# A change to a kernel

A Trainium2 kernel in Tile for eight cores. Each change is traced through the code before it is run; then its result is given, and at the end why.

## The inputs

From the reference program:

~~~python
kernel_name = 'mk_seq_postln_d1_jaxref_r8_39c0b5'
~~~

The reference program's inputs, by name, type and shape, before any split over the cores:

~~~text
L0_attn_x: bfloat16 [1, 2048, 128]
L0_attn_W_dq: bfloat16 [64, 128]
L0_attn_W_uq: bfloat16 [128, 64]
L0_attn_W_dkv: bfloat16 [64, 128]
L0_attn_W_uk: bfloat16 [128, 64]
L0_attn_W_uv: bfloat16 [128, 64]
L0_attn_W_o: bfloat16 [128, 128]
L0_ffn_w_router: bfloat16 [128, 8]
L0_ffn_wi: bfloat16 [8, 128, 512]
L0_ffn_wo: bfloat16 [8, 512, 128]
~~~

## The kernel

This version passes the check below.

~~~python
from concourse import mybir
import concourse.bass as bass
F32 = mybir.dt.float32
BF = mybir.dt.bfloat16
F16 = mybir.dt.float16
I32 = mybir.dt.int32
U32 = mybir.dt.uint32
ALU = mybir.AluOpType
AF = mybir.ActivationFunctionType
AX = mybir.AxisListType
ET = mybir.EngineType
RG = [list(range(8))]
SCALE = 8.0 ** -0.5
EPS = 1e-5
CAP = 80.0
HEAD = 155.0
TOP = 212.0
SAFE = 1e-30
def input_shard_spec():
    return {"L0_attn_W_o": (("core_a", "core_b", "hbm"), None)}
def exchange(tc, o, i, **k):
    with tc.collective(replica_groups=RG, shared_outs=[o], sems=1) as cc:
        (r,) = cc.sems
        inc = cc.remote_dma_broadcast_einops(o, i, remote_sem=r, **k)
        cc.wait_inc(r, inc, acquire=[o])
def kernel(tc, ins, outs):
    nc = tc.nc
    with tc.sbuf_pool(name="const", bufs=1) as cp, tc.sbuf_pool(name="work", bufs=1) as wp, \
            tc.psum_pool(name="ps", bufs=1) as ps:
        with tc.manual_schedule(engines={ET.PE, ET.Activation, ET.DVE}):
            body(tc, nc, ins, outs[0], cp, wp, ps)
def body(tc, nc, ins, out, cp, wp, ps):
    x = ins["L0_attn_x"]
    V_, A_, T_, G_ = nc.vector, nc.scalar, nc.tensor, nc.gpsimd
    def sb(shape, dt, name):
        return cp.tile(shape, dt, name=name)
    def tmp(shape, dt, name, bufs=2):
        return wp.tile(shape, dt, name=name, tag=name, bufs=bufs)
    cnt = [0]
    def bank(i):
        return ps.tile([128, 512], F32, name=f"bank{i}", tag=f"bank{i}", bufs=1, offset=2048 * i)
    def pair():
        i = cnt[0] % 3
        cnt[0] += 1
        return i
    def stile():
        i = pair()
        return ps.tile([128, 2, 512], F32, name=f"pair{i}", tag=f"pair{i}", bufs=1, offset=4096 * i)
    def stwo():
        i = pair()
        return bank(2 * i), bank(2 * i + 1)
    def mtile():
        return bank(7)
    iop = sb([128, 1], I32, "iop")
    ioc = sb([128, 128], F32, "ioc")
    wuq = sb([128, 64], BF, "wuq")
    wuk = sb([128, 64], BF, "wuk")
    wuv = sb([128, 64], BF, "wuv")
    wdq = sb([64, 128], BF, "wdq")
    wdkv = sb([64, 128], BF, "wdkv")
    wo_s = sb([16, 128], BF, "wo_s")
    xt = sb([128, 2, 8, 128], BF, "xt")
    warm = sb([128, 128], BF, "warm")
    A_.preload_act_table_set("natural_log_exp_and_others")
    nc.sync.dma_start(out=wuq[:], in_=ins["L0_attn_W_uq"][:, :])
    nc.sync.dma_start(out=wuk[:], in_=ins["L0_attn_W_uk"][:, :])
    nc.sync.dma_start(out=wdq[:], in_=ins["L0_attn_W_dq"][:, :])
    nc.sync.dma_start(out=wdkv[:], in_=ins["L0_attn_W_dkv"][:, :])
    for hf in range(2):
        nc.sync.dma_start(out=xt[:, hf], in_=x[0, 1024 * hf:1024 * hf + 1024, :].rearrange("(p j) c -> p j c", j=8))
    V_.memset(warm[:], 0.5)
    G_.iota(iop[:], [[0, 1]], base=0, channel_multiplier=1)
    G_.iota(ioc[:], [[1, 128]], base=0, channel_multiplier=0, allow_small_or_imprecise_dtypes=True)
    G_.dma_start(out=wo_s[:], in_=ins["L0_attn_W_o"][:, :])
    G_.dma_start(out=wuv[:], in_=ins["L0_attn_W_uv"][:, :])
    pid_v = V_.partition_id()
    pid_g = G_.partition_id()
    pid_s = nc.sync.partition_id()
    iopf = sb([128, 1], F32, "iopf")
    V_.tensor_copy(iopf[:], iop[:])
    idf = sb([128, 128], F32, "idf")
    V_.tensor_scalar(idf[:], ioc[:], iopf[:, 0:1], None, ALU.is_equal)
    idb = sb([128, 128], BF, "idb")
    V_.tensor_copy(idb[:], idf[:])
    PH = sb([128, 4, 32], F16, "PH")
    PL = sb([128, 4, 32], F16, "PL")
    G_.memset(PH[:], 0.0)
    G_.memset(PL[:], 0.0)
    wdqs = sb([64, 16], F32, "wdqs")
    G_.tensor_copy(wdqs[:], wdq[:, bass.ds(pid_g * 16, 16)])
    wdkv32 = sb([64, 128], F32, "wdkv32")
    G_.tensor_copy(wdkv32[:], wdkv[:])
    CP = sb([128, 4, 4, 128], F16, "CP")
    G_.memset(CP[:, 2], 0.0)
    V = sb([128, 16, 2, 9], F32, "V")
    G_.memset(V[:, :, :, 8:9], 1.0)
    qmi = sb([128, 1], I32, "qmi")
    V_.tensor_single_scalar(qmi[:], iop[:], 31, ALU.bitwise_and)
    qm = sb([128, 1], F32, "qm")
    V_.tensor_copy(qm[:], qmi[:])
    row0 = sb([128, 1], F32, "row0")
    t0 = sb([128, 1], F32, "t0")
    t1 = sb([128, 1], F32, "t1")
    mnk = sb([128, 1], F32, "mnk")
    mnq = sb([128, 1], F32, "mnq")
    idh = sb([128, 128], F16, "idh")
    hkm = sb([128, 2, 128], F16, "hkm")
    hm = sb([128, 2], F32, "hm")
    hbi = sb([128, 1], I32, "hbi")
    hb = sb([128, 1], F32, "hb")
    WSC = bank(6)
    def keep_warm(n, cols=512, dst=None):
        for _ in range(n):
            T_.matmul((WSC if dst is None else dst)[:, 0:cols], warm[:],
                      warm[:].unsqueeze(1).to_broadcast([128, cols // 128, 128]), start=True, stop=True)
    keep_warm(5)
    keep_warm(1, 128)
    m = mtile()
    T_.matmul(m[0:64, 0:128], wuq[:], idb[:], start=True, stop=True)
    T_.matmul(m[0:64, 128:192], wuq[:], wuk[:], start=True, stop=True)
    keep_warm(2)
    U = sb([64, 64], F32, "U")
    V_.tensor_copy(U[:], m[0:64, 128:192])
    uqs = sb([64, 16], BF, "uqs")
    V_.tensor_copy(uqs[:], m[0:64, bass.ds(pid_v * 16, 16)])
    V_.tensor_single_scalar(row0[:], qm[:], 0.0, ALU.is_equal)
    V_.tensor_single_scalar(t0[:], qm[:], 9.0, ALU.is_ge)
    V_.tensor_single_scalar(t1[:], qm[:], 17.0, ALU.is_ge)
    V_.tensor_single_scalar(hbi[:], iop[:], 5, ALU.logical_shift_right)
    V_.tensor_single_scalar(mnq[:], t1[:], -1.0, ALU.mult)
    V_.tensor_sub(mnk[:], t1[:], t0[:])
    V_.tensor_copy(hb[:], hbi[:])
    w = mtile()
    T_.matmul(w[0:64, 64:80], U[:], wdqs[:], start=True, stop=True)
    T_.matmul(w[:, 0:16], wdq[:], uqs[:], start=True, stop=True)
    keep_warm(1)
    kv = sb([64, 16], F32, "kv")
    V_.tensor_copy(kv[:], w[0:64, 64:80])
    V_.tensor_add(mnk[:], mnk[:], row0[:])
    for h in range(2):
        V_.tensor_single_scalar(hm[:, h:h + 1], hb[:], float(h), ALU.is_equal)
    V_.tensor_copy(idh[:], idf[:])
    T_.matmul(w[:, 16:32], wdkv32[:], kv[:], start=True, stop=True)
    w4 = w[:, 0:32].rearrange("p (g d) -> p g d", g=4).unsqueeze(2).to_broadcast([128, 4, 3, 8])
    PH4 = PH[:, :, 1:25].rearrange("p g (a d) -> p g a d", a=3)
    PL4 = PL[:, :, 1:25].rearrange("p g (a d) -> p g a d", a=3)
    V_.tensor_copy(PH4, w4)
    V_.tensor_tensor(PL4, w4, PH4, ALU.subtract)
    xT = sb([128, 2048], BF, "xT")
    def transpose_x(g, dst):
        hf, lo = g // 2, 64 * (g % 2)
        sv = dst.rearrange("c (p j) -> c j p", j=8)
        for j in range(8):
            T_.matmul(sv[:, j, :], xt[lo:lo + 64, hf, j, :], idb[lo:lo + 64, lo:lo + 64], start=True, stop=True)
    QA = sb([128, 2048], F16, "QA")
    KA = sb([128, 2048], F16, "KA")
    WT = {0: PH, 1: PL}
    def project(dst, qk, G):
        cols = slice(512 * G, 512 * G + 512)
        for n in range(2):
            for par in range(2):
                T_.matmul(dst[64 * par:64 * par + 64, :],
                          WT[n][:, 2 * qk:2 * qk + 2, :].rearrange("p h c -> p (h c)"), xT[:, cols],
                          start=n == 0, stop=n == 1)
    kxs = []
    def norm_a(blocks, nv):
        for n_, blk in enumerate(blocks):
            T_.matmul(nv[:, 32 * n_:32 * n_ + 32], xT[:, 128 * blk:128 * blk + 128], PH[:, :, 1:9],
                      start=True, stop=True)
    def norm_b(sq, nb):
        n2 = sb([128, 4, nb], F32, f"n2{nb}")
        V_.reduce_sum(n2[:].rearrange("p g b -> p b g"), sq[:].rearrange("p (b g d) -> p b g d", b=nb, g=4), axis=AX.X)
        return n2
    def norm_c(n2, nb, nv):
        T_.matmul(nv[0:2 * nb, 384:512], n2[:, 2:4, :].rearrange("p h b -> p (h b)"), idf[:], start=True, stop=True)
        km = tmp([24, 1], F32, "km")
        V_.reduce_max(km[0:2 * nb], nv[0:2 * nb, 384:512], axis=AX.X)
        return km
    def norm_d(km, nb, nv):
        T_.matmul(nv[:, 0:2 * nb], km[0:2 * nb, 0:1].to_broadcast([2 * nb, 128]), idf[0:2 * nb, 0:2 * nb],
                  start=True, stop=True)
        kx = sb([128, 2], F32, f"kx{len(kxs)}")
        V_.reduce_max(kx[:], nv[:, 0:2 * nb].rearrange("p (h b) -> p h b", h=2), axis=AX.X)
        if kxs:
            V_.tensor_tensor(kx[:], kx[:], kxs[-1][:], ALU.max)
        kxs.append(kx)
    def norm_e(n2, nb):
        b9 = tmp([128, 12, 2], F32, "b9")
        V_.scalar_tensor_tensor(b9[:, 0:nb], n2[:, 0:2, :].rearrange("p h b -> p b h"), 9.05,
                                kxs[-1][:].unsqueeze(1).to_broadcast([128, nb, 2]), ALU.mult, ALU.mult)
        bi = tmp([128, 12, 2], I32, "bi")
        V_.tensor_single_scalar(bi[:, 0:nb], b9[:, 0:nb].bitcast(I32), 1, ALU.logical_shift_right)
        bs = sb([128, nb, 2], I32, f"bs{nb}")
        V_.tensor_single_scalar(bs[:], bi[:, 0:nb], 0x1FC00000, ALU.add)
        return bs
    def sample(G, hq, dst):
        for i in range(1 if G == 0 else 0, 4):
            T_.matmul(dst[:, 128 * i:128 * i + 128], hq[:, 128 * i:128 * i + 128], hkm[:, :, 0:64],
                      start=True, stop=True)
    def sample0(hq, dst):
        T_.matmul(dst[:, 0:256], hq[:, 0:128], hkm[:].rearrange("p h k -> p (h k)"), start=True, stop=True)
        for h in range(2):
            T_.matmul(dst[:, 128 * h:128 * h + 128], idb[:], negm[:], start=False, stop=True, skip_group_check=True)
    def ref_max(cm, dst, i0):
        V_.reduce_max(cm[:, i0:4].rearrange("p i h -> p (i h)"),
                      dst[:, 128 * i0:512].rearrange("p (i h k) -> p (i h) k", i=4 - i0, h=2), axis=AX.X)
    def ref_place(G, cm, bs, b0):
        i0 = 1 if G == 0 else 0
        cr = tmp([128, 4, 2], F32, "cr")
        V_.scalar_tensor_tensor(cr[:, i0:4], bs[:].bitcast(F32)[:, b0 + i0:b0 + 4, :], -3 * (TOP + HEAD), cm[:, i0:4],
                                ALU.add, ALU.max)
        if i0:
            V_.tensor_copy(cr[:, 0, :], cm[:, 0, :])
        V_.tensor_scalar(CP[:, G].rearrange("p i (a h z) -> p i a h z", a=2, h=2)[:, :, :, :, 0],
                         cr[:].unsqueeze(2).to_broadcast([128, 4, 2, 2]), -1.0 / 3, -HEAD, ALU.mult, ALU.add)
    def place_ref(G, dst):
        for i in range(4):
            T_.matmul(dst[:, 128 * i:128 * i + 128], CP[:, G, i, :], idh[:], start=False, stop=True,
                      skip_group_check=True)
    def low(dst, hi, mn, src):
        V_.scalar_tensor_tensor(dst, hi, mn[:, 0:1], src, ALU.mult, ALU.add)
    def hik(dst, src, act):
        if act:
            A_.activation(dst, src, AF.Identity, bias=row0[:, 0:1])
        else:
            V_.tensor_scalar(dst, src, row0[:, 0:1], None, ALU.add)
    def hiq(dst, src, act):
        if act:
            A_.activation(dst, src, AF.Copy)
        else:
            V_.tensor_copy(dst, src)
    def qc(G):
        return slice(512 * G, 512 * G + 512)
    WVh = sb([128, 16], F16, "WVh")
    WVl = sb([128, 16], F16, "WVl")
    woT = sb([128, 16], BF, "woT")
    kvv = sb([64, 16], F32, "kvv")
    def value_weights_a(m):
        T_.matmul(m[:, 0:16], wo_s[:], idb[0:16, 0:16], start=True, stop=True)
        A_.activation(woT[:], m[:, 0:16], AF.Copy)
    def value_weights_b(m):
        T_.matmul(m[0:64, 16:32], wuv[:], woT[:], start=True, stop=True)
        A_.activation(kvv[:], m[0:64, 16:32], AF.Copy)
    def value_weights_c(m):
        T_.matmul(m[:, 32:48], wdkv32[:], kvv[:], start=True, stop=True)
        A_.activation(WVh[:], m[:, 32:48], AF.Copy)
        V_.tensor_tensor(WVl[:], m[:, 32:48], WVh[:], ALU.subtract)
    negm = sb([128, 128], BF, "negm")
    negT = sb([128, 128], BF, "negT")
    hk0 = sb([128, 512], F16, "hk0")
    hk1 = sb([128, 512], F16, "hk1")
    hq2 = sb([128, 512], F16, "hq2")
    bk0, bq2, bx0, bx1, bx2, bx3 = bank(0), bank(1), bank(2), bank(3), bank(4), bank(5)
    nv = WSC
    transpose_x(0, bx0[:])
    A_.activation(xT[:, 0:512], bx0[:], AF.Copy)
    transpose_x(2, bx2[:])
    V_.tensor_copy(xT[:, 1024:1536], bx2[:])
    transpose_x(1, bx1[:])
    A_.activation(xT[:, 512:1024], bx1[:], AF.Copy)
    transpose_x(3, bx3[:])
    bw = mtile()
    value_weights_a(bw)
    project(bk0[:], 1, 0)
    for h in range(2):
        A_.activation(hkm[:, h, :], bk0[:, 0:128], AF.Copy, scale=hm[:, h:h + 1])
    value_weights_b(bw)
    project(bq2[:], 0, 2)
    hiq(hq2[:], bq2[:], False)
    norm_a(range(12), nv)
    sq = sb([128, 384], F32, "sq12")
    A_.activation(sq[:], nv[:, 0:384], AF.Square)
    n2 = norm_b(sq, 12)
    value_weights_c(bw)
    hik(hk0[:], bk0[:], True)
    ms = mtile()
    sample(2, hq2, ms[:])
    km = norm_c(n2, 12, nv)
    cm2 = tmp([128, 4, 2], F32, "cm")
    ref_max(cm2, ms, 0)
    bk1 = bank(2)
    project(bk1[:], 1, 1)
    norm_d(km, 12, nv)
    bs = norm_e(n2, 12)
    A_.activation(xT[:, 1536:2048], bx3[:], AF.Copy)
    hik(hk1[:], bk1[:], True)
    ref_place(2, cm2, bs, 8)
    keep_warm(2, dst=bank(4))
    low(KA[:, qc(0)], hk0[:], mnk, bk0[:])
    place_ref(2, bq2[:])
    low(QA[:, qc(2)], hq2[:], mnq, bq2[:])
    low(KA[:, qc(1)], hk1[:], mnk, bk1[:])
    sel = sb([128, 18], F32, "sel")
    mT = sb([128, 128], F32, "mT")
    W15 = sb([128, 15, 128], BF, "W15")
    Wp = sb([128, 8, 128], BF, "Wp")
    onesb = sb([128, 128], BF, "onesb")
    epst = sb([128, 1], F32, "epst")
    wr = sb([128, 8], BF, "wr")
    wr32 = sb([128, 8], F32, "wr32")
    wrc = sb([128, 8], F32, "wrc")
    cen = sb([128, 128], F32, "cen")
    xo = sb([128, 2, 128], BF, "xo")
    wi = sb([128, 8, 512], BF, "wi")
    wo = sb([128, 8, 4, 128], BF, "wo")
    nc.sync.dma_start(out=xo[:], in_=x[0, :, :].rearrange("(T p r) c -> p T r c", T=2, r=8)[:, :, bass.ds(pid_s, 1), :])
    nc.sync.dma_start(out=wr[:], in_=ins["L0_ffn_w_router"][:, :])
    for hh in range(2):
        nc.sync.dma_start(out=wi[:, 4 * hh:4 * hh + 4, :],
                          in_=ins["L0_ffn_wi"][4 * hh:4 * hh + 4].rearrange("e h f -> h e f"))
        nc.sync.dma_start(out=wo[:, 4 * hh:4 * hh + 4, :, :],
                          in_=ins["L0_ffn_wo"][4 * hh:4 * hh + 4].rearrange("e (p f) h -> p e f h", f=4))
    G_.memset(CP[:, 0:2], 0.0)
    G_.tensor_scalar(negm[:], ioc[:], iopf[:, 0:1], -1e30, ALU.is_gt, ALU.mult)
    G_.tensor_scalar(negT[:], ioc[:], iopf[:, 0:1], -1e30, ALU.is_lt, ALU.mult)
    G_.tensor_scalar(mT[:], ioc[:], iopf[:, 0:1], None, ALU.is_ge)
    G_.memset(CP[:, 3], 0.0)
    G_.memset(epst[:], EPS)
    strict = sb([128, 128], BF, "strict")
    G_.tensor_scalar(strict[:], ioc[:], iopf[:, 0:1], None, ALU.is_gt)
    G_.tensor_copy(W15[:, 0:8, :], strict[:].unsqueeze(1).to_broadcast([128, 8, 128]))
    incl = sb([128, 128], BF, "incl")
    G_.tensor_copy(incl[:], mT[:])
    G_.tensor_copy(W15[:, 8:15, :], incl[:].unsqueeze(1).to_broadcast([128, 7, 128]))
    G_.tensor_copy(Wp[:].rearrange("p s q -> p (s q)"),
                   W15[:].rearrange("p s q -> p (s q)")[:, bass.ds(pid_g * 128, 1024)])
    G_.memset(onesb[:], 1.0)
    G_.tensor_copy(wr32[:], wr[:])
    G_.tensor_single_scalar(cen[:], idf[:], 1.0 / 128, ALU.subtract)
    tgt = sb([128, 1], F32, "tgt")
    def consts():
        V_.tensor_scalar(hbi[:], iop[:], 5, 1, ALU.logical_shift_right, ALU.bitwise_and)
        V_.tensor_copy(hb[:], hbi[:])
        V_.scalar_tensor_tensor(tgt[:], hb[:], 9.0, qm[:], ALU.mult, ALU.add)
        V_.scalar_tensor_tensor(tgt[:], t0[:], -100.0, tgt[:], ALU.mult, ALU.add)
        V_.tensor_scalar(sel[:], ioc[:, 0:18], tgt[:, 0:1], None, ALU.is_equal)
    def router_const():
        m = mtile()
        T_.matmul(m[:, 0:8], cen[:], wr32[:], start=True, stop=True)
        V_.tensor_copy(wrc[:], m[:, 0:8])
    def values(b0, nb, m=None):
        m = mtile() if m is None else m
        for n_ in range(nb):
            blk = b0 + n_
            for n, W_ in enumerate((WVh, WVl)):
                T_.matmul(m[:, 16 * n_:16 * n_ + 16], xT[:, 128 * blk:128 * blk + 128], W_[:], start=n == 0, stop=n == 1)
        V_.tensor_copy(V[:, b0:b0 + nb, :, 0:8], m[:, 0:16 * nb].rearrange("p (b h d) -> p b h d", b=nb, h=2))
    st = {}
    def late_q(G):
        m = mtile()
        project(m[:], 0, G)
        q32 = tmp([128, 512], F32, "q32")
        V_.tensor_copy(q32[:], m[:])
        hq_ = tmp([128, 512], F16, "hql")
        G_.tensor_copy(hq_[:], q32[:])
        G_.tensor_tensor(QA[:, qc(G)], hq_[:], mnq[:, 0:1].to_broadcast([128, 512]), ALU.mult)
        qp = sb([128, 512], F16, f"qp{G}")
        G_.tensor_tensor(qp[:], QA[:, qc(G)], q32[:], ALU.add)
        st["hq%d" % G], st["qp%d" % G] = hq_, qp
    def late_place(G):
        m = mtile()
        for i in range(4):
            T_.matmul(m[:, 128 * i:128 * i + 128], CP[:, G, i, :], idh[:], start=True, stop=True)
        V_.tensor_tensor(QA[:, qc(G)], m[:], st["qp%d" % G][:], ALU.add)
    def late_k(G):
        m = mtile() if G == 3 else WSC
        hk_ = tmp([128, 512], F16, "hkl", 1)
        project(m[:], 1, G)
        hik(hk_[:], m[:], False)
        low(KA[:, qc(G)], hk_[:], mnk, m[:])
    def late_sample(G, b0):
        cm = tmp([128, 4, 2], F32, "cm")
        m = mtile()
        sample(G, st["hq%d" % G], m[:])
        ref_max(cm, m, 1 if G == 0 else 0)
        if G == 0:
            st["cm0"] = cm
        else:
            ref_place(G, cm, st["bs3"] if G == 3 else bs, b0)
    def group0_sample0():
        m = mtile()
        sample0(st["hq0"], m)
        cm = st["cm0"]
        V_.reduce_max(cm[:, 0, :], m[:, 0:256].rearrange("p (h k) -> p h k", h=2), axis=AX.X)
        ref_place(0, cm, bs, 0)
    def norm3_a():
        m = mtile()
        norm_a(range(12, 16), m[:])
        nqk = tmp([128, 128], F32, "nqk")
        V_.tensor_copy(nqk[:], m[:, 0:128])
        sq = sb([128, 128], F32, "sq4")
        G_.tensor_tensor(sq[:], nqk[:], nqk[:], ALU.mult)
        st["sq3"] = sq
    def norm3_c():
        st["n3"] = norm_b(st["sq3"], 4)
        st["km"] = norm_c(st["n3"], 4, mtile())
    def norm3_d():
        norm_d(st["km"], 4, mtile())
        st["bs3"] = norm_e(st["n3"], 4)
    st["yt"] = WSC
    def units(G):
        full = [[[(j, 0, 512, 0)], [(j + 1, 0, 512, 0)]] for j in range(0, 4 * G, 2)]
        return full + [[[(4 * G, 0, 512, 0)], [(4 * G + 1, 128, 384, 0)]],
                       [[(4 * G + 2, 256, 256, 0), (4 * G + 3, 384, 128, 256)]]]
    def scores(G, unit, exact=False):
        ts = [stile() for _ in unit]
        for t, tile_ in zip(ts, unit):
            for (j, off, wdt, col) in tile_:
                for h in range(2):
                    r = 32 * (2 * (j % 2) * (len(tile_) == 1) + h)
                    T_.matmul(t[:, h, col:col + wdt], KA[r:r + 32, 128 * j:128 * j + 128],
                              QA[r:r + 32, 512 * G + off:512 * G + off + wdt], start=True, stop=True)
                if (j == 0 and G == 0) or (exact and j >= 4 * G):
                    for h in range(2):
                        T_.matmul(t[:, h, col:col + 128], idb[:], negT[:], start=False, stop=True, skip_group_check=True)
        Ps = []
        for t, tile_ in zip(ts, unit):
            wtot = sum(c[2] for c in tile_)
            P = tmp([128, 2, 512], F32, "P", 9)
            A_.activation(P[:, :, 0:wtot], t[:, :, 0:wtot], AF.Exp, scale=SCALE)
            Ps.append(P)
        return Ps
    def mask(G, unit, Ps, last):
        for P, tile_ in zip(Ps, unit):
            for (j, off, wdt, col) in tile_:
                if j >= 4 * G and j > 0:
                    (V_ if last else G_).tensor_tensor(P[:, :, col:col + 128], P[:, :, col:col + 128],
                                                       mT[:].unsqueeze(1).to_broadcast([128, 2, 128]), ALU.mult)
    def pv(G, unit, Ps):
        yt = st["yt"]
        for P, tile_ in zip(Ps, unit):
            for (j, off, wdt, col) in tile_:
                for h in range(2):
                    r = 32 * (2 * (j % 2) + h)
                    T_.matmul(yt[r:r + 9, off:off + wdt], V[:, j, h, :], P[:, h, col:col + wdt],
                              start=j < 2, stop=j >= 4 * G + 2)
    Y = sb([128, 2, 8, 16], F32, "Y")
    def finish_a(G, last):
        ysb = tmp([128, 512], F32, "ysb")
        yt = st["yt"]
        if last:
            A_.activation(ysb[:], yt[:], AF.Copy)
        else:
            V_.tensor_copy(ysb[:], yt[:])
        if G == 1:
            V_.memset(yt[64:128, 0:128], 0.0)
        st["ysb"] = ysb
    okc = sb([128, 2], F32, "okc")
    def finish_b(G, exact=False):
        b = G % 2
        ysb = st["ysb"]
        m = mtile()
        mv = m[:, 0:144].rearrange("p (s c) -> p s c", s=8)
        yv = ysb[:].rearrange("p (t s) -> p s t", s=8)
        for a in range(2):
            for S in range(8):
                p0 = 64 * b + 32 * a
                T_.matmul(mv[p0:p0 + 32, S, :], yv[:, S, 32 * a:32 * a + 32], sel[:], start=True, stop=True)
        rng = slice(64 * b, 64 * b + 64)
        mvh = mv[rng].rearrange("p s (h c) -> p s h c", h=2)
        rec = tmp([128, 8, 2], F32, "rec")
        V_.reciprocal(rec[rng], mvh[:, :, :, 8])
        yn = tmp([128, 8, 16], F32, "yn")
        V_.tensor_tensor(yn[rng].rearrange("p s (h d) -> p s h d", h=2), mvh[:, :, :, 0:8],
                         rec[rng].unsqueeze(3).to_broadcast([64, 8, 2, 8]), ALU.mult)
        exchange(tc, Y[rng, G // 2], yn[rng], rearrange="R p S c -> S p R c")
        if not exact:
            ok = tmp([128, 8, 2], F32, "ok")
            V_.tensor_single_scalar(ok[rng], mvh[:, :, :, 8], SAFE, ALU.is_ge)
            V_.tensor_reduce(okc[rng, G // 2:G // 2 + 1], ok[rng].rearrange("p s h -> p (s h)"), axis=AX.X, op=ALU.min)
    def ln_stats(z, name):
        s6 = tmp([128, 6], F32, name + "s")
        V_.bn_stats(s6[:], z)
        mv = tmp([128, 2], F32, name + "m")
        V_.bn_aggr(mv[:], s6[:])
        lnv = tmp([128, 1], F32, name + "l")
        A_.activation(lnv[:], mv[:, 1:2], AF.Ln, bias=epst[:, 0:1])
        r = tmp([128, 1], F32, name + "r")
        A_.activation(r[:], lnv[:], AF.Exp, scale=-0.5)
        return mv, r
    def ln_apply(dst, z, mv, r):
        V_.tensor_scalar(dst, z, mv[:, 0:1], r[:, 0:1], ALU.subtract, ALU.mult)
    x1 = sb([128, 2, 128], F32, "x1")
    OUT = sb([128, 2, 128], BF, "OUT")
    ALLO = sb([128, 2, 8, 128], BF, "ALLO")
    mo = [dict(), dict()]
    def moe_z(T):
        z = tmp([128, 128], F32, "z")
        V_.tensor_add(z[:], Y[:, T].rearrange("p r c -> p (r c)"), xo[:, T, :])
        m = bank((7, 0)[T])
        T_.matmul(m[:, 0:128], z[:], idf[:], start=True, stop=True)
        mo[T].update(z=z, zm=m)
    def moe_zT(T):
        zT = tmp([128, 128], F32, "zT")
        V_.tensor_copy(zT[:], mo[T]["zm"][:, 0:128])
        m = bank((7, 1)[T])
        T_.matmul(m[:, 0:8], zT[:], wrc[:], start=True, stop=True)
        mo[T]["lgs"] = m
    def moe_route(T):
        lg = mo[T]["lgs"]
        mx = tmp([128, 8], F32, "mx")
        ix = tmp([128, 8], U32, "ix")
        V_.max_with_indices(mx[:], ix[:], lg[:, 0:8])
        ixf = tmp([128, 2], F32, "ixf")
        V_.tensor_copy(ixf[:], ix[:, 0:2])
        mk17 = tmp([128, 17], BF, "mk")
        mk = mk17[:, 0:16].rearrange("p (k e) -> p k e", k=2)
        V_.tensor_tensor(mk, ioc[:, 0:8].unsqueeze(1).to_broadcast([128, 2, 8]),
                         ixf[:].unsqueeze(2).to_broadcast([128, 2, 8]), ALU.is_equal)
        V_.tensor_tensor(mk17[:, 16:17], okc[:, 0:1], okc[:, T:T + 1], ALU.mult)
        MA = tmp([128, 8, 17], BF, "MA")
        exchange(tc, MA[:], mk17[:], repeat="R p c -> S p R c")
        mo[T]["lnm"], mo[T]["lnr"] = ln_stats(mo[T]["z"][:], "ln1")
        ln_apply(x1[:, T, :], mo[T]["z"][:], mo[T]["lnm"], mo[T]["lnr"])
        m = bank((7, 2)[T])
        T_.matmul(m[:, 0:128], x1[:, T, :], idf[:], start=True, stop=True)
        xTb = tmp([128, 128], BF, "xTb")
        if T == 1:
            A_.activation(xTb[:], m[:, 0:128], AF.Copy)
        else:
            V_.tensor_copy(xTb[:], m[:, 0:128])
        mo[T].update(MA=MA, mk=mk, mx=mx, xTb=xTb)
    def moe_gates(T):
        mx, mk, r = mo[T]["mx"], mo[T]["mk"], mo[T]["lnr"]
        nmx = tmp([128, 1], F32, "nmx")
        V_.tensor_scalar(nmx[:], mx[:, 0:1], r[:, 0:1], -1.0, ALU.mult, ALU.mult)
        ex = tmp([128, 8], F32, "ex")
        sm = tmp([128, 1], F32, "sm")
        A_.activation(ex[:], mx[:], AF.Exp, bias=nmx[:, 0:1], scale=r[:, 0:1], accum_out=sm[:])
        rs = tmp([128, 1], F32, "rs")
        V_.reciprocal(rs[:], sm[:])
        gt = tmp([128, 2], F32, "gt")
        V_.tensor_scalar(gt[:], ex[:, 0:2], rs[:, 0:1], None, ALU.mult)
        gm = tmp([128, 2, 8], F32, "gm")
        V_.tensor_tensor(gm[:], mk, gt[:].unsqueeze(2).to_broadcast([128, 2, 8]), ALU.mult)
        mo[T]["gm"] = gm
    bad = sb([1, 1], I32, "bad")
    def moe_pos(T):
        MA, gm = mo[T]["MA"], mo[T]["gm"]
        pos = mtile()
        for k in range(8):
            T_.matmul(pos[:, 0:16], Wp[:, k, :], MA[:, 7 - k, 0:16], start=k == 0, stop=False)
        for k in range(8):
            T_.matmul(pos[:, 8:16], onesb[:], MA[:, k, 0:8], start=False, stop=k == 7)
        if T == 1:
            for k in range(8):
                T_.matmul(pos[0:1, 16:17], onesb[:, 0:1], MA[:, k, 16:17], start=k == 0, stop=k == 7)
        cb2 = tmp([128, 16], F32, "cb2")
        V_.scalar_tensor_tensor(cb2[:], pos[:, 0:16], CAP, gm[:].rearrange("p k e -> p (k e)"), ALU.is_lt, ALU.mult)
        cb = tmp([128, 8], F32, "cb")
        V_.tensor_add(cb[:], cb2[:, 0:8], cb2[:, 8:16])
        mo[T]["cb"] = cb
        if T == 1:
            V_.tensor_scalar(bad[:], pos[0:1, 16:17], -1.0, 1024.0, ALU.mult, ALU.add)
    def ffn_in(T, e, hp, act):
        for f in range(4):
            T_.matmul(hp[:, 128 * f:128 * f + 128], wi[:, e, f::4], mo[T]["xTb"][:], start=True, stop=True)
        hT = tmp([128, 512], BF, "hT%d" % T, 6)
        if act:
            A_.activation(hT[:], hp, AF.Relu)
        else:
            V_.tensor_relu(hT[:], hp)
        mo[T]["h%d" % e] = hT
    def ffn_out(T, e, o):
        hT = mo[T]["h%d" % e]
        for f in range(4):
            T_.matmul(o, hT[:, 128 * f:128 * f + 128], wo[:, e, f, :], start=f == 0, stop=f == 3)
    def combine(T, e, o):
        if e == 0:
            mo[T]["acc"] = tmp([128, 128], F32, "acc")
        acc = mo[T]["acc"]
        V_.scalar_tensor_tensor(acc[:], o, mo[T]["cb"][:, e:e + 1], x1[:, T, :] if e == 0 else acc[:], ALU.mult, ALU.add)
    def moe_end(T):
        acc = mo[T]["acc"]
        mv, r = ln_stats(acc[:], "ln2")
        ln_apply(OUT[:, T, :], acc[:], mv, r)
        exchange(tc, ALLO[:, T], OUT[:, T, :], repeat="R p c -> S p R c")
        nc.sync.dma_start(out=out[0, 1024 * T:1024 * T + 1024, :].rearrange("(p r) c -> p (r c)", r=8),
                          in_=ALLO[:, T].rearrange("p r c -> p (r c)"))
    def ffn0_in(e):
        m = mtile()
        ffn_in(0, e, m[:], e >= 3 and e % 2 == 1)
    def ffn0_out(*es):
        m = mtile()
        for n_, e in enumerate(es):
            ffn_out(0, e, m[:, 128 * n_:128 * n_ + 128])
        for n_, e in enumerate(es):
            combine(0, e, m[:, 128 * n_:128 * n_ + 128])
    def ffn_all(T, between):
        Oa, Ob = bank(4), bank(5)
        hp = [bank(i)[:] for i in range(4)]
        def o1(e):
            return (Oa if e < 4 else Ob)[:, 128 * (e % 4):128 * (e % 4) + 128]
        for e in range(4):
            ffn_in(T, e, hp[e], e % 2 == 0)
        ffn_out(T, 0, o1(0))
        ffn_out(T, 1, o1(1))
        ffn_in(T, 4, hp[0], True)
        ffn_in(T, 5, hp[1], False)
        between()
        ffn_out(T, 2, o1(2))
        ffn_out(T, 3, o1(3))
        ffn_in(T, 6, hp[2], True)
        ffn_in(T, 7, hp[3], False)
        for e in range(4, 8):
            ffn_out(T, e, o1(e))
        cb = mo[T]["cb"]
        tt = tmp([128, 5, 128], F32, "tt", 1)
        t0_ = tmp([128, 128], F32, "t0_")
        for e in range(4):
            A_.activation(t0_[:] if e == 0 else tt[:, e - 1, :], o1(e), AF.Copy, scale=cb[:, e:e + 1])
        V_.scalar_tensor_tensor(tt[:, 3, :], o1(4), cb[:, 4:5], x1[:, T, :], ALU.mult, ALU.add)
        V_.scalar_tensor_tensor(tt[:, 4, :], o1(5), cb[:, 5:6], t0_[:], ALU.mult, ALU.add)
        V_.scalar_tensor_tensor(tt[:, 3, :], o1(6), cb[:, 6:7], tt[:, 3, :], ALU.mult, ALU.add)
        V_.scalar_tensor_tensor(tt[:, 4, :], o1(7), cb[:, 7:8], tt[:, 4, :], ALU.mult, ALU.add)
        acc = tmp([128, 128], F32, "acc")
        V_.reduce_sum(acc[:], tt[:].rearrange("p e c -> p c e"), axis=AX.X)
        mo[T]["acc"] = acc
    def L(f, *a):
        return lambda: f(*a)
    steps = [(G, u) for G in (2, 1, 0, 3) for u in units(G)]
    def warm0(n):
        return lambda: keep_warm(n, dst=WSC)
    fills = {
        0: ([L(values, 0, 8), L(late_k, 2)], [L(late_q, 1), warm0(2)]),
        1: ([warm0(2)], [L(late_sample, 1, 4)]),
        2: ([], [L(late_q, 0)]),
        3: ([consts], [L(late_place, 1)]),
        4: ([L(late_sample, 0, 0)], [group0_sample0]),
        5: ([L(values, 8, 8)], [L(late_place, 0)]),
        6: ([norm3_a], [L(late_q, 3)]),
        7: ([norm3_c], [norm3_d]),
        8: ([L(finish_b, 2)], [L(late_sample, 3, 0)]),
        9: ([], [L(late_place, 3)]),
        10: ([router_const], [L(late_k, 3)]),
        12: ([L(finish_b, 1)], []),
        14: ([L(finish_b, 0)], []),
        15: ([], [L(moe_z, 0)]),
        16: ([L(moe_zT, 0)], [L(moe_route, 0)]),
        17: ([L(moe_gates, 0)], [L(ffn0_in, 0)]),
        18: ([L(ffn0_in, 1)], [L(moe_pos, 0)]),
        19: ([L(ffn0_out, 0, 1)], [L(ffn0_in, 2)]),
        20: ([L(ffn0_in, 3)], []),
    }
    N = len(steps)
    Pq = {}
    nxt = 0
    for k in range(N + 2):
        if k < N:
            Pq[k] = scores(*steps[k])
        if 0 < k <= N:
            p = k - 1
            mask(*steps[p], Pq[p], p >= N - 2)
        for f in fills.get(k, ([], []))[0]:
            f()
        while nxt < N and nxt + 2 <= k:
            G, u = steps[nxt]
            pv(G, u, Pq.pop(nxt))
            nxt += 1
            if nxt == N or steps[nxt][0] != G:
                finish_a(G, nxt == N)
        for f in fills.get(k, ([], []))[1]:
            f()
    finish_b(3)
    ffn0_out(2, 3)
    ffn0_in(4)
    ffn0_in(5)
    moe_z(1)
    ffn0_out(4, 5)
    moe_zT(1)
    ffn0_in(6)
    moe_route(1)
    ffn0_in(7)
    moe_gates(1)
    ffn0_out(6, 7)
    moe_end(0)
    ffn_all(1, L(moe_pos, 1))
    moe_end(1)
    flag = nc.values_load(bad[0:1, 0:1], min_val=0, max_val=1024)
    with tc.If(flag > 0):
        cm = sb([128, 4, 2, 5], F32, "cmx")
        for G in range(4):
            V_.memset(cm[:], -1e30)
            for i in range(4):
                q0 = 512 * G + 128 * i
                for n_, k0 in enumerate(range(0, q0 + 128, 512)):
                    wd = min(512, q0 + 128 - k0)
                    for h in range(2):
                        t = bank(h)
                        T_.matmul(t[:, 0:wd], QA[32 * h:32 * h + 32, q0:q0 + 128], KA[32 * h:32 * h + 32, k0:k0 + wd],
                                  start=True, stop=True)
                        if k0 + wd == q0 + 128:
                            T_.matmul(t[:, wd - 128:wd], idb[:], negm[:], start=False, stop=True,
                                      skip_group_check=True)
                        V_.reduce_max(cm[:, i, h, n_:n_ + 1], t[:, 0:wd], axis=AX.X)
            cr = tmp([128, 4, 2], F32, "cr")
            V_.reduce_max(cr[:], cm[:], axis=AX.X)
            V_.tensor_scalar(CP[:, G].rearrange("p i (a h z) -> p i a h z", a=2, h=2)[:, :, :, :, 0],
                             cr[:].unsqueeze(2).to_broadcast([128, 4, 2, 2]), -1.0, None, ALU.mult)
            m = mtile()
            for i in range(4):
                T_.matmul(m[:, 128 * i:128 * i + 128], CP[:, G, i, :], idh[:], start=True, stop=True)
            V_.tensor_tensor(QA[:, qc(G)], m[:], QA[:, qc(G)], ALU.add)
        for G in (2, 1, 0, 3):
            for unit in units(G):
                pv(G, unit, scores(G, unit, True))
            finish_a(G, False)
            finish_b(G, True)
        for T in range(2):
            moe_z(T)
            moe_zT(T)
            moe_route(T)
            moe_gates(T)
            ffn_all(T, L(moe_pos, T))
            moe_end(T)
~~~

## The check

Each version is built for the chip and then run in the instruction-level simulator with its race detector on. The run must end, and the outputs must be finite and agree with the reference within bounds. A version can fail by a data race, a semaphore race, a deadlock, NaN or inf, wrong values, a read of memory that it has not written, or a refusal by the build. The simulator fills memory that was never written with NaN and refuses most reads of bytes that still belong to an earlier tile. Tile gives a tile its slot at its first write; tiles of one tag take their slots in the order in which the code first writes them, while other ready work may be reordered; a deadlock over slots is found when the kernel is built.

## Change 1, to the kernel above

~~~diff
--- before.py
+++ after.py
@@ -91,7 +91,7 @@
     wdkv32 = sb([64, 128], F32, "wdkv32")
     G_.tensor_copy(wdkv32[:], wdkv[:])
     CP = sb([128, 4, 4, 128], F16, "CP")
-    G_.memset(CP[:, 2], 0.0)
+    G_.memset(CP[:, 1], 0.0)
     V = sb([128, 16, 2, 9], F32, "V")
     G_.memset(V[:, :, :, 8:9], 1.0)
     qmi = sb([128, 1], I32, "qmi")
@@ -168,7 +168,7 @@
             T_.matmul(nv[:, 32 * n_:32 * n_ + 32], xT[:, 128 * blk:128 * blk + 128], PH[:, :, 1:9],
                       start=True, stop=True)
     def norm_b(sq, nb):
-        n2 = sb([128, 4, nb], F32, f"n2{nb}")
+        n2 = sb([128, 4, nb], F32, f"n2{len(kxs)}")
         V_.reduce_sum(n2[:].rearrange("p g b -> p b g"), sq[:].rearrange("p (b g d) -> p b g d", b=nb, g=4), axis=AX.X)
         return n2
     def norm_c(n2, nb, nv):
@@ -190,7 +190,7 @@
                                 kxs[-1][:].unsqueeze(1).to_broadcast([128, nb, 2]), ALU.mult, ALU.mult)
         bi = tmp([128, 12, 2], I32, "bi")
         V_.tensor_single_scalar(bi[:, 0:nb], b9[:, 0:nb].bitcast(I32), 1, ALU.logical_shift_right)
-        bs = sb([128, nb, 2], I32, f"bs{nb}")
+        bs = sb([128, nb, 2], I32, f"bs{len(kxs)}")
         V_.tensor_single_scalar(bs[:], bi[:, 0:nb], 0x1FC00000, ALU.add)
         return bs
     def sample(G, hq, dst):
@@ -250,46 +250,45 @@
     hk0 = sb([128, 512], F16, "hk0")
     hk1 = sb([128, 512], F16, "hk1")
     hq2 = sb([128, 512], F16, "hq2")
-    bk0, bq2, bx0, bx1, bx2, bx3 = bank(0), bank(1), bank(2), bank(3), bank(4), bank(5)
+    bk0, bq1, bx0, bx1, bx2, bx3 = bank(0), bank(1), bank(2), bank(3), bank(4), bank(5)
     nv = WSC
     transpose_x(0, bx0[:])
     A_.activation(xT[:, 0:512], bx0[:], AF.Copy)
-    transpose_x(2, bx2[:])
-    V_.tensor_copy(xT[:, 1024:1536], bx2[:])
     transpose_x(1, bx1[:])
-    A_.activation(xT[:, 512:1024], bx1[:], AF.Copy)
-    transpose_x(3, bx3[:])
+    V_.tensor_copy(xT[:, 512:1024], bx1[:])
     bw = mtile()
     value_weights_a(bw)
     project(bk0[:], 1, 0)
     for h in range(2):
         A_.activation(hkm[:, h, :], bk0[:, 0:128], AF.Copy, scale=hm[:, h:h + 1])
     value_weights_b(bw)
-    project(bq2[:], 0, 2)
-    hiq(hq2[:], bq2[:], False)
-    norm_a(range(12), nv)
-    sq = sb([128, 384], F32, "sq12")
-    A_.activation(sq[:], nv[:, 0:384], AF.Square)
-    n2 = norm_b(sq, 12)
+    project(bq1[:], 0, 1)
+    hiq(hq2[:], bq1[:], False)
+    norm_a(range(8), nv)
+    sq = sb([128, 256], F32, "sq8a")
+    A_.activation(sq[:], nv[:, 0:256], AF.Square)
+    n2 = norm_b(sq, 8)
     value_weights_c(bw)
     hik(hk0[:], bk0[:], True)
     ms = mtile()
-    sample(2, hq2, ms[:])
-    km = norm_c(n2, 12, nv)
+    sample(1, hq2, ms[:])
+    km = norm_c(n2, 8, nv)
     cm2 = tmp([128, 4, 2], F32, "cm")
     ref_max(cm2, ms, 0)
     bk1 = bank(2)
     project(bk1[:], 1, 1)
-    norm_d(km, 12, nv)
-    bs = norm_e(n2, 12)
-    A_.activation(xT[:, 1536:2048], bx3[:], AF.Copy)
+    norm_d(km, 8, nv)
+    bs = norm_e(n2, 8)
     hik(hk1[:], bk1[:], True)
-    ref_place(2, cm2, bs, 8)
-    keep_warm(2, dst=bank(4))
+    ref_place(1, cm2, bs, 4)
+    transpose_x(2, bx2[:])
+    transpose_x(3, bx3[:])
     low(KA[:, qc(0)], hk0[:], mnk, bk0[:])
-    place_ref(2, bq2[:])
-    low(QA[:, qc(2)], hq2[:], mnq, bq2[:])
+    place_ref(1, bq1[:])
+    low(QA[:, qc(1)], hq2[:], mnq, bq1[:])
     low(KA[:, qc(1)], hk1[:], mnk, bk1[:])
+    A_.activation(xT[:, 1024:1536], bx2[:], AF.Copy)
+    V_.tensor_copy(xT[:, 1536:2048], bx3[:])
     sel = sb([128, 18], F32, "sel")
     mT = sb([128, 128], F32, "mT")
     W15 = sb([128, 15, 128], BF, "W15")
@@ -310,11 +309,11 @@
                           in_=ins["L0_ffn_wi"][4 * hh:4 * hh + 4].rearrange("e h f -> h e f"))
         nc.sync.dma_start(out=wo[:, 4 * hh:4 * hh + 4, :, :],
                           in_=ins["L0_ffn_wo"][4 * hh:4 * hh + 4].rearrange("e (p f) h -> p e f h", f=4))
-    G_.memset(CP[:, 0:2], 0.0)
+    G_.memset(CP[:, 0], 0.0)
     G_.tensor_scalar(negm[:], ioc[:], iopf[:, 0:1], -1e30, ALU.is_gt, ALU.mult)
     G_.tensor_scalar(negT[:], ioc[:], iopf[:, 0:1], -1e30, ALU.is_lt, ALU.mult)
     G_.tensor_scalar(mT[:], ioc[:], iopf[:, 0:1], None, ALU.is_ge)
-    G_.memset(CP[:, 3], 0.0)
+    G_.memset(CP[:, 2:4], 0.0)
     G_.memset(epst[:], EPS)
     strict = sb([128, 128], BF, "strict")
     G_.tensor_scalar(strict[:], ioc[:], iopf[:, 0:1], None, ALU.is_gt)
@@ -363,7 +362,7 @@
             T_.matmul(m[:, 128 * i:128 * i + 128], CP[:, G, i, :], idh[:], start=True, stop=True)
         V_.tensor_tensor(QA[:, qc(G)], m[:], st["qp%d" % G][:], ALU.add)
     def late_k(G):
-        m = mtile() if G == 3 else WSC
+        m = mtile()
         hk_ = tmp([128, 512], F16, "hkl", 1)
         project(m[:], 1, G)
         hik(hk_[:], m[:], False)
@@ -376,27 +375,27 @@
         if G == 0:
             st["cm0"] = cm
         else:
-            ref_place(G, cm, st["bs3"] if G == 3 else bs, b0)
+            ref_place(G, cm, st["bs8"] if G >= 2 else bs, b0)
     def group0_sample0():
         m = mtile()
         sample0(st["hq0"], m)
         cm = st["cm0"]
         V_.reduce_max(cm[:, 0, :], m[:, 0:256].rearrange("p (h k) -> p h k", h=2), axis=AX.X)
         ref_place(0, cm, bs, 0)
-    def norm3_a():
-        m = mtile()
-        norm_a(range(12, 16), m[:])
-        nqk = tmp([128, 128], F32, "nqk")
-        V_.tensor_copy(nqk[:], m[:, 0:128])
-        sq = sb([128, 128], F32, "sq4")
+    def norm8_a():
+        m = mtile()
+        norm_a(range(8, 16), m[:])
+        nqk = tmp([128, 256], F32, "nqk")
+        V_.tensor_copy(nqk[:], m[:, 0:256])
+        sq = sb([128, 256], F32, "sq8b")
         G_.tensor_tensor(sq[:], nqk[:], nqk[:], ALU.mult)
-        st["sq3"] = sq
-    def norm3_c():
-        st["n3"] = norm_b(st["sq3"], 4)
-        st["km"] = norm_c(st["n3"], 4, mtile())
-    def norm3_d():
-        norm_d(st["km"], 4, mtile())
-        st["bs3"] = norm_e(st["n3"], 4)
+        st["sq8"] = sq
+    def norm8_c():
+        st["n8"] = norm_b(st["sq8"], 8)
+        st["km"] = norm_c(st["n8"], 8, mtile())
+    def norm8_d():
+        norm_d(st["km"], 8, mtile())
+        st["bs8"] = norm_e(st["n8"], 8)
     st["yt"] = WSC
     def units(G):
         full = [[[(j, 0, 512, 0)], [(j + 1, 0, 512, 0)]] for j in range(0, 4 * G, 2)]
@@ -579,7 +578,7 @@
                           in_=ALLO[:, T].rearrange("p r c -> p (r c)"))
     def ffn0_in(e):
         m = mtile()
-        ffn_in(0, e, m[:], e >= 3 and e % 2 == 1)
+        ffn_in(0, e, m[:], False)
     def ffn0_out(*es):
         m = mtile()
         for n_, e in enumerate(es):
@@ -618,29 +617,31 @@
         mo[T]["acc"] = acc
     def L(f, *a):
         return lambda: f(*a)
-    steps = [(G, u) for G in (2, 1, 0, 3) for u in units(G)]
+    steps = [(G, u) for G in (1, 0, 2, 3) for u in units(G)]
     def warm0(n):
         return lambda: keep_warm(n, dst=WSC)
     fills = {
-        0: ([L(values, 0, 8), L(late_k, 2)], [L(late_q, 1), warm0(2)]),
-        1: ([warm0(2)], [L(late_sample, 1, 4)]),
-        2: ([], [L(late_q, 0)]),
-        3: ([consts], [L(late_place, 1)]),
-        4: ([L(late_sample, 0, 0)], [group0_sample0]),
-        5: ([L(values, 8, 8)], [L(late_place, 0)]),
-        6: ([norm3_a], [L(late_q, 3)]),
-        7: ([norm3_c], [norm3_d]),
-        8: ([L(finish_b, 2)], [L(late_sample, 3, 0)]),
-        9: ([], [L(late_place, 3)]),
-        10: ([router_const], [L(late_k, 3)]),
-        12: ([L(finish_b, 1)], []),
-        14: ([L(finish_b, 0)], []),
-        15: ([], [L(moe_z, 0)]),
-        16: ([L(moe_zT, 0)], [L(moe_route, 0)]),
-        17: ([L(moe_gates, 0)], [L(ffn0_in, 0)]),
-        18: ([L(ffn0_in, 1)], [L(moe_pos, 0)]),
-        19: ([L(ffn0_out, 0, 1)], [L(ffn0_in, 2)]),
-        20: ([L(ffn0_in, 3)], []),
+        0: ([L(values, 0, 8)], [L(late_q, 0), warm0(2)]),
+        1: ([warm0(2)], [L(late_sample, 0, 0)]),
+        2: ([], [group0_sample0]),
+        3: ([L(late_place, 0)], [L(late_q, 2)]),
+        4: ([norm8_a], [norm8_c]),
+        5: ([norm8_d, L(late_sample, 2, 0), consts], [L(late_place, 2)]),
+        6: ([L(finish_b, 1)], [L(late_k, 2)]),
+        7: ([L(values, 8, 8)], [L(late_q, 3)]),
+        8: ([L(finish_b, 0)], [L(late_sample, 3, 4)]),
+        9: ([router_const], [L(late_place, 3)]),
+        10: ([L(late_k, 3)], [L(moe_z, 0)]),
+        11: ([L(moe_zT, 0)], [L(moe_route, 0)]),
+        12: ([L(moe_gates, 0)], [L(ffn0_in, 0)]),
+        13: ([L(ffn0_in, 1)], [L(moe_pos, 0)]),
+        14: ([L(finish_b, 2)], [L(ffn0_out, 0, 1)]),
+        15: ([L(ffn0_in, 2)], [L(ffn0_in, 3)]),
+        16: ([L(ffn0_out, 2, 3)], [L(ffn0_in, 4)]),
+        17: ([L(ffn0_in, 5)], [L(ffn0_out, 4, 5)]),
+        18: ([L(ffn0_in, 6)], [L(ffn0_in, 7)]),
+        19: ([L(ffn0_out, 6, 7)], []),
+        20: ([], []),
     }
     N = len(steps)
     Pq = {}
@@ -662,18 +663,11 @@
         for f in fills.get(k, ([], []))[1]:
             f()
     finish_b(3)
-    ffn0_out(2, 3)
-    ffn0_in(4)
-    ffn0_in(5)
+    moe_end(0)
     moe_z(1)
-    ffn0_out(4, 5)
     moe_zT(1)
-    ffn0_in(6)
     moe_route(1)
-    ffn0_in(7)
     moe_gates(1)
-    ffn0_out(6, 7)
-    moe_end(0)
     ffn_all(1, L(moe_pos, 1))
     moe_end(1)
     flag = nc.values_load(bad[0:1, 0:1], min_val=0, max_val=1024)
@@ -701,7 +695,7 @@
             for i in range(4):
                 T_.matmul(m[:, 128 * i:128 * i + 128], CP[:, G, i, :], idh[:], start=True, stop=True)
             V_.tensor_tensor(QA[:, qc(G)], m[:], QA[:, qc(G)], ALU.add)
-        for G in (2, 1, 0, 3):
+        for G in (1, 0, 2, 3):
             for unit in units(G):
                 pv(G, unit, scores(G, unit, True))
             finish_a(G, False)
~~~

### Trace

1. Hunks in order.
 - Early `G_.memset` now clears `CP[:, 1]` instead of `CP[:, 2]`.
 - The names `n2…` and `bs…` take `len(kxs)`.
 - The prologue is built on query group 1: `bq1` in bank 1, norms over 8 blocks, `bk1` in bank 2, `bx2`/`bx3` (banks 4, 5) filled later, `keep_warm(2, dst=bank(4))` gone.
 - The later memsets cover `CP[:, 0]` and `CP[:, 2:4]`.
 - `late_k` always takes bank 7.
 - `late_sample` picks `bs8` for G≥2.
 - `norm3_*` becomes `norm8_*` (blocks 8..15).
 - `ffn0_in` always uses DVE.
 - Group order is 1, 0, 2, 3, in the main path and in the `If`.
 - `fills` is rewritten, and the tail order changes.

2. CP clears. `ref_place` writes only some columns of `CP[:, G]`, and `place_ref`/`late_place` read all 128. Group 1 is cleared by the early memset, before `ref_place(1, cm2, bs, 4)`. Groups 0, 2 and 3 are cleared by the two later memsets, written ahead of any late `ref_place`. All four groups are covered once, and no clear lands after a placement in program order.

3. Names. The first `norm_b` runs with `kxs` empty, giving `n20`; its `norm_e` runs after `norm_d` appended, giving `bs1`. The second pair gives `n21` and `bs2`. With `nb` both would have been `n28`/`bs8`, so the rename keeps two live tiles apart. `sq8a` and `sq8b` are distinct too. Growth: sq 1536+512 becomes 1024+1024 bytes, nqk 2×512 becomes 2×1024. That is about 1 KiB, small.

4. Norm shapes. `norm_a(range(8), nv)` fills columns 0:256 of bank 6; the Square reads 0:256; `b=8, g=4` leaves d=8. `norm_c` writes `nv[0:16, 384:512]` and `km[0:16]` fits the [24,1] tile. `norm_d` writes 16 columns. `b9[:, 0:8]` fits 12. Indices into bs: group 1 uses 4..7, group 0 uses 1..3, group 2 uses 0..3 of `bs8`, group 3 uses 4..7. All lie inside 8.

5. Prologue banks. Does `bk1 = bank(2)` meet `bx0`? `bx0` was last read by the ACT copy to `xT[:, 0:512]`, written earlier, so the tag order is bx0, bk1. `bx2`, `bx3` are first written by the late `transpose_x(2)` and `transpose_x(3)` and are the first tiles of their tags. The transposes use row tiles 0 and 64, into different banks 4 and 5, so the row-tile collision that the Trainium skill's PSUM page describes for one bank does not arise. PE order is norm_d, transposes, `place_ref(1)`; DVE order is norm_e, ref_place, low, low, low, xT copy. `place_ref` waits for DVE's ref_place, and DVE's low of QA waits for `place_ref`. No cycle.

6. Accumulation on `bq1`. `project` runs n=0 with start on both 64-partition halves, then n=1 without. `place_ref` adds with `start=False` on all columns, whose bits are set by then. The values match the earlier scheme on another group.

7. Step numbers: G=1 has 4 units (0..3), G=0 has 2 (4, 5), G=2 has 6 (6..11), G=3 has 8 (12..19); N=20, and k runs to 21. `units` are consumed by pv at k = step+2.

8. First trip, k=0. Scores take pair 0 (banks 0, 1) and pair 1 (banks 2, 3), needing KA blocks 0, 1 and QA of group 1, both written by `low`. k=1 takes pair 2 (banks 4, 5), whose readers are the two xT copies, and pair 0 again after its exp. `values(0, 8)` at k=0 precedes pv at k=2.

9. Group 0 at k=4 needs QA of group 0: late_q at 0, late_sample at 1, group0_sample0 at 2, late_place first at 3. `cm0` lives between; the tag `cm` has two slots and the next `cm` comes at k=5. Closed.

10. Group 2 at k=6: late_q(2) at 3, norm8_a and norm8_c at 4, then `norm8_d`, `late_sample(2, 0)` at 5, late_place(2) second at 5. `st["bs8"]` exists before its use. The diagonal keys (j=8) are first read at k=10; late_k(2) is at 6. V blocks 8.. are first read by pv at k=12; `values(8, 8)` is at 7. Group 3 at k=12: late_q 7, late_sample 8, late_place 9; KA block 12 is needed at k=18, and late_k(3) is at 10. The `hql` slots alternate: hq0 is last read at k=2, and hq3 arrives at 7.

11. Accumulator bank 6. Does group 0 still find zeros at `yt[64:128, 0:128]`, which its j=1 product (off 128) never writes? The memset sits in `finish_a` under `if G == 1`, and group 0 follows group 1 in both the main list and the fallback. The start flag clears bits, not data, as the skill's PSUM page states, so the zeros survive. Rows outside the nine used were filled by `keep_warm` and `warm0`, so `ysb` is finite; `sel` weights them by zero. `warm0` ends at k=1, before the first pv at k=2.

12. finish_b. finish_a(1) is at k=5, finish_b(1) at 6; finish_a(0) at 7, finish_b(0) at 8; finish_a(2) at 13, finish_b(2) at 14; finish_a(3) at 21, finish_b(3) after the loop. `st["ysb"]` is read before it is replaced. `consts` at k=5 writes `sel` before k=6.

13. MoE on half 0. Y[:, 0] and okc column 0 need groups 0 and 1, complete at k=8; `moe_z(0)` is at 10. `router_const` at 9 precedes moe_zT at 11. Does a bank-7 tile held across fills meet another? `zm` spans k=10 second to k=11 first, `lgs` spans k=11 first to second; nothing takes bank 7 inside. moe_pos(0) at 13 makes `cb` before combine at 14. hT0 holds at most a few of 6 slots. `finish_b(2)` comes before `ffn0_out(0, 1)` at 14 and uses its own tile.

14. Exchanges. All eight cores run one order: Y for 1, 0, MA0, Y for 2, 3, OUT0, MA1, OUT1. The Y slices are disjoint; `moe_z(0)` reads only `Y[:, 0]`, not the slices written at k=14 and after. Each exchange keeps its own wait with `acquire=[o]`. okc column 1 is complete before `moe_route(1)`.

15. Values. Does bounding groups 0 and 1 by the first eight blocks' key norm lose cover? Their queries score keys below block 8 only. Group 2 now uses the maximum over all 16, a looser but valid bound, as for group 3. `ok` still tests the denominators, and the `If` recomputes.

16. Weighing. No fault was met. The riskiest new dependence is group 0's zero strip in bank 6, closed by `if G == 1` with G=0 next. A small doubt remains over group 2's looser reference, and over slot timing across overlapping bank tags. The forecast is a pass.

Verdict before the run: it passes the check (chance of passing: 85 in 100).

### Result

The version passed the check.

## Why change 1 passed

A near version read memory that it had not written, or went out of bounds:

~~~text
concourse.bass_interp.WorkerFailure: Worker process crashed during simulation: 1 (exit code 1), 2 (exit code 1), 3 (exit code 1), 4 (exit code 1), 5 (exit code 1), 6 (exit code 1), 7 (exit code 1), 8 (exit code 1)
Worker 1 raised RuntimeError: Attempt to read data for sbuf tensor CP_147 (id: 23) accessed memory that's partially uninitialized
(The other workers' errors are in this exception's `raised`, and on stderr.)
~~~

From that version to this one:

~~~diff
--- before.py
+++ after.py
@@ -92,5 +92,5 @@
     G_.tensor_copy(wdkv32[:], wdkv[:])
     CP = sb([128, 4, 4, 128], F16, "CP")
-    G_.memset(CP[:, 2], 0.0)
+    G_.memset(CP[:, 1], 0.0)
     V = sb([128, 16, 2, 9], F32, "V")
     G_.memset(V[:, :, :, 8:9], 1.0)
@@ -310,9 +310,9 @@
         nc.sync.dma_start(out=wo[:, 4 * hh:4 * hh + 4, :, :],
                           in_=ins["L0_ffn_wo"][4 * hh:4 * hh + 4].rearrange("e (p f) h -> p e f h", f=4))
-    G_.memset(CP[:, 0:2], 0.0)
+    G_.memset(CP[:, 0], 0.0)
     G_.tensor_scalar(negm[:], ioc[:], iopf[:, 0:1], -1e30, ALU.is_gt, ALU.mult)
     G_.tensor_scalar(negT[:], ioc[:], iopf[:, 0:1], -1e30, ALU.is_lt, ALU.mult)
     G_.tensor_scalar(mT[:], ioc[:], iopf[:, 0:1], None, ALU.is_ge)
-    G_.memset(CP[:, 3], 0.0)
+    G_.memset(CP[:, 2:4], 0.0)
     G_.memset(epst[:], EPS)
     strict = sb([128, 128], BF, "strict")
~~~

`place_ref(1, bq1[:])` is where it could have broken. `ref_place` writes `CP[:, G]` only at z = 0 of each 32-column block: 4 of the 128 columns (0, 32, 64, 96) for each `i`. `place_ref` then reads all 128 as `CP[:, G, i, :]`, so the other 124 must have been zeroed earlier. The line that keeps this right is the early `G_.memset(CP[:, 1], 0.0)`.

The near version still cleared `CP[:, 2]` early, as the old order starting with group 2 needed. Its clear of group 1, `G_.memset(CP[:, 0:2], 0.0)`, stood after `place_ref(1, …)`. Tile follows program order on a tile's bytes, so that clear could not serve the earlier read. The message names `CP_147` as "partially uninitialized", which fits 4 columns written out of 128. It names no instruction; the reader is likely the first matmul of `place_ref(1)`.

The second hunk completes the swap: `CP[:, 2:4]` clears groups 2 and 3 before `late_place`, and `CP[:, 0]` clears group 0. With the first hunk alone, `CP[:, 2]` would be cleared nowhere (not run).

The deciding rule, that unwritten memory may as a rule not be read, comes from the stated check and the message; which bytes are written comes from the code.

On a chip. No chip run of this version is shown, and a pass in the simulator leaves that open.

The trace in hindsight. The forecast was right. Step 2 decided it: it set the columns `ref_place` writes against the 128 that are read and found the clear of group 1 ahead of `ref_place(1, cm2, bs, 4)`, which is the very line the near version lacked. Two wordings are false, and neither bears on the result. Step 16 calls the zero strip a new dependence, but the old order 2, 1, 0, 3 also ran group 0 right after group 1. Step 3 says the rename keeps two live tiles apart, but `bs1` is last read at k = 2 and `bs2` is first written at k = 5, and `n20` is last read in the prologue, before `n21` is written at k = 4. The other steps hold. Recounted and agreeing: 4 + 2 + 6 + 8 = 20 units, `pv` two steps later, `finish_a` at k = 5, 7, 13 and 21, and the names `n20`, `bs1`, `n21`, `bs2`. Step 16 named the zero strip in bank 6 as the riskiest dependence; the near version broke at the `CP` clear instead. The pass shows that neither of the two doubts step 16 left fails this check: group 2's looser reference, though the pass does not show whether the `If` recomputed, and slot timing over the overlapping bank tags, which is settled when the kernel is built.

To carry over. When a change alters which group is handled first, check that the zero fill of a partly written buffer moves with it: for each group, find the clear that precedes the first full-width read in program order.
